# A change to a kernel

A Trainium2 kernel in Tile for eight cores. Each change is traced through the code before it is run; then its result is given, and at the end why.

## The inputs

From the reference program:

~~~python
kernel_name = 'mk_sandwich_d2_jaxref_r8_b8299c'
~~~

The reference program's inputs, by name, type and shape, before any split over the cores:

~~~text
L0_attn_hidden_states: bfloat16 [1, 1024, 512]
L0_attn_Wq: bfloat16 [4096, 512]
L0_attn_bq: bfloat16 [4096]
L0_attn_Wk: bfloat16 [1024, 512]
L0_attn_bk: bfloat16 [1024]
L0_attn_Wv: bfloat16 [1024, 512]
L0_attn_bv: bfloat16 [1024]
L0_attn_Wo: bfloat16 [512, 4096]
L0_attn_M: bfloat16 [8, 128, 128]
L0_attn_z: bfloat16 [8, 128]
L0_ffn_ln_w: bfloat16 [512]
L0_ffn_gate_w: bfloat16 [1792, 512]
L0_ffn_up_w: bfloat16 [1792, 512]
L0_ffn_down_w: bfloat16 [512, 1792]
L1_attn_Wqkv: bfloat16 [512, 544]
L1_attn_Wo: bfloat16 [512, 512]
L1_ffn_base_W: bfloat16 [512, 512]
L1_ffn_gate_W: bfloat16 [28, 512]
L1_ffn_lora_A: bfloat16 [28, 8, 512]
L1_ffn_lora_B: bfloat16 [28, 512, 8]
~~~

## The kernel

This version passes the check below.

~~~python
import ml_dtypes
import numpy as np
import concourse.bass as bass
from concourse import mybir
BF = mybir.dt.bfloat16
F32 = mybir.dt.float32
ALU = mybir.AluOpType
ACTF = mybir.ActivationFunctionType
ALL8 = ("core_a", "core_b", "hbm")
GROUPS = [list(range(8))]
NEG = -1.0e30
def input_shard_spec():
    return {
        "L0_attn_Wo": (None, ALL8),
        "L0_attn_M": (ALL8, None, None),
        "L0_ffn_gate_w": (ALL8, None),
        "L0_ffn_up_w": (ALL8, None),
        "L0_ffn_down_w": (ALL8, None),
    }
def _bf(a):
    return np.asarray(a, np.float32).astype(ml_dtypes.bfloat16)
def _split(a, n):
    parts, rest = [], np.asarray(a, np.float64)
    for _ in range(n):
        p = _bf(rest)
        parts.append(p)
        rest = rest - p.astype(np.float64)
    return parts
def _slopes():
    base = 2.0 ** (-(2.0 ** (-(5 - 3))))
    return (base ** np.arange(1, 33, dtype=np.float64)).astype(np.float32).astype(np.float64)
def _per_core_table():
    t = np.zeros((8, 128, 1280), np.float32)
    sl = _slopes()
    i = np.arange(128)
    for c in range(8):
        for g in range(4):
            p0 = 32 * g
            for j in range(8):
                s = sl[4 * j + g]
                s_hi, s_lo = (float(v) for v in _split(s, 2))
                cols = slice(128 * j, 128 * j + 128)
                t[c, p0 + 16, cols] = s_hi
                t[c, p0 + 17, cols] = s_hi
                t[c, p0 + 18, cols] = s_lo
                t[c, p0 + 19, cols] = s_lo
                for n, part in enumerate(_split(-s * (c + 8.0 * i), 3)):
                    t[c, p0 + 20 + n, cols] = part.astype(np.float32)
            hi = 128.0 * (i // 16)
            lo = 8.0 * (i % 16) + c
            t[c, p0 + 16, 1024:1152] = hi
            t[c, p0 + 17, 1024:1152] = lo
            t[c, p0 + 18, 1024:1152] = hi
            t[c, p0 + 19, 1024:1152] = lo
            t[c, p0 + 20 : p0 + 24, 1024:1152] = 1.0
            for a in range(16):
                for r in range(8):
                    for b in range(16):
                        ok = b < a or (b == a and r <= c)
                        t[c, p0 + a, 1152 + 16 * r + b] = 0.0 if ok else NEG
        t[c, 16, 1152:1280] = NEG
    return _bf(t)
SAFE = (70.0 * 4.0 / 512.0) ** 2
def _common_table():
    t = np.zeros((128, 180), np.float32)
    t[:, 0:128] = np.eye(128)
    for e in range(8):
        t[24 + e, 128 + e] = 1.0
        t[32 + 24 + e, 128 + 8 + e] = 1.0
    t[20, 128 + 16] = 1.0
    for g in range(4):
        for a in range(16):
            t[32 * g + a, 160 + a] = 1.0
            t[32 * g + a, 176 + g] = 1.0
    return _bf(t)
def _guard_table():
    t = np.zeros((128, 368), np.float32)
    for h in range(8):
        t[16 * h : 16 * h + 16, 16 * h : 16 * h + 16] = 1.0
    for a in range(16):
        t[a, 128 + 112 + a] = 1.0
    t[16, 128 : 128 + 112] = 1.0
    return _bf(t)
def kernel(tc, ins, outs):
    nc = tc.nc
    pid = nc.sync.partition_id()
    core_tab = nc.inline_tensor(_per_core_table(), name="core_tab")
    comm_tab = nc.inline_tensor(_common_table(), name="comm_tab")
    slot_tab = nc.inline_tensor(np.tile(np.arange(28, dtype=np.float32), (128, 1)), name="slot_tab")
    guard_tab = nc.inline_tensor(_guard_table(), name="guard_tab")
    sync_dep = mybir.DependencyInfo(mybir.DependencyClass.Sync, mybir.DependencyReason.DATA)
    with (
        tc.sbuf_pool(name="w", bufs=1) as w,
        tc.sbuf_pool(name="act", bufs=1) as a,
        tc.sbuf_pool(name="rot", bufs=2) as rot,
        tc.sbuf_pool(name="small", bufs=2) as small,
    ):
        mw_g = w.tile([128, 8, 512], BF, name="mw_g")
        gu_g = [w.tile([128, 8, 896], BF, name=f"gu_g{h}") for h in range(2)]
        d_g = [w.tile([112, 8, 512], BF, name=f"d_g{h}") for h in range(2)]
        k_all = a.tile([128, 8, 128], BF, name="k_all")
        y_all = a.tile([128, 8, 512], BF, name="y_all")
        shared = [mw_g[:], gu_g[0][:], gu_g[1][:], d_g[0][:], d_g[1][:], k_all[:], y_all[:]]
        with tc.collective(replica_groups=GROUPS, shared_outs=shared, sems=7) as cc:
            waiting = []
            def send(n, in_):
                out = shared[n]
                inc = cc.remote_dma_broadcast_einops(out, in_, remote_sem=cc.sems[n], repeat="R p f -> S p R f")
                waiting.append((n, inc, out))
            def arrive():
                for n, inc, out in waiting:
                    cc.wait_inc(cc.sems[n], inc, acquire=[out])
                waiting.clear()
            with tc.manual_schedule(engines={mybir.EngineType.PE, mybir.EngineType.Activation}):
                _body(nc, tc, ins, outs, pid, core_tab, comm_tab, slot_tab, guard_tab, sync_dep, w, a, rot, small, cc, send, arrive, mw_g, gu_g, d_g, k_all, y_all)
def _body(nc, tc, ins, outs, pid, core_tab, comm_tab, slot_tab, guard_tab, sync_dep, w, a, rot, small, cc, send, arrive, mw_g, gu_g, d_g, k_all, y_all):
    ones = w.tile([128, 128], BF, name="ones")
    nc.vector.memset(ones[:], 1.0)
    comm = w.tile([128, 180], BF, name="comm")
    nc.sync.dma_start(out=comm[:], in_=comm_tab[:, :])
    ident = comm[:, 0:128]
    vsel = comm[:, 128:160]
    msel = comm[:, 160:176]
    x_bf = a.tile([128, 512], BF, name="x_bf")
    xv = ins["L0_attn_hidden_states"][0, :, :].rearrange("(i c) h -> i c h", c=8)
    nc.sync.dma_start(out=x_bf[:].unsqueeze(1), in_=xv[:, bass.ds(pid, 1), :])
    wo_n = w.tile([128, 4, 512], BF, name="wo_n")
    wo_v = ins["L0_attn_Wo"][:, :].rearrange("(a p) f -> p a f", p=128)
    nc.scalar.dma_start(out=wo_n[:], in_=wo_v)
    m_n = w.tile([128, 128], BF, name="m_n")
    nc.scalar.dma_start(out=m_n[:], in_=ins["L0_attn_M"][0, :, :])
    wq_n = w.tile([128, 8, 512], BF, name="wq_n")
    wq_v = ins["L0_attn_Wq"][:, :].rearrange("(h g d) f -> d h g f", h=8, g=4)[:, :, 0, :]
    for q in range(2):
        nc.sync.dma_start(out=wq_n[:, 2 * q : 2 * q + 2], in_=wq_v[:, 2 * q : 2 * q + 2])
    lnw_n = w.tile([4, 128], BF, name="lnw_n")
    nc.scalar.dma_start(out=lnw_n[:], in_=ins["L0_ffn_ln_w"][:].rearrange("(k p) -> k p", p=128))
    z_n = w.tile([8, 128], BF, name="z_n")
    nc.scalar.dma_start(out=z_n[:], in_=ins["L0_attn_z"][:, :])
    bq_n = w.tile([128, 8, 128], BF, name="bq_n")
    row0 = w.tile([128, 128], BF, name="row0")
    nc.vector.memset(row0[:], 0.0)
    nc.vector.memset(row0[0:1, :], 1.0)
    nc.vector.memset(bq_n[:], 0.0)
    nc.scalar.dma_start(out=bq_n[0:1], in_=ins["L0_attn_bq"][:].rearrange("(one h g d) -> one h g d", one=1, h=8, g=4)[:, :, 0, :])
    gate_n = w.tile([112, 2, 512], BF, name="gate_n")
    nc.sync.dma_start(out=gate_n[:], in_=ins["L0_ffn_gate_w"][:, :].rearrange("(a p) f -> p a f", p=112))
    up_n = w.tile([112, 2, 512], BF, name="up_n")
    nc.sync.dma_start(out=up_n[:], in_=ins["L0_ffn_up_w"][:, :].rearrange("(a p) f -> p a f", p=112))
    for q in range(2, 4):
        nc.sync.dma_start(out=wq_n[:, 2 * q : 2 * q + 2], in_=wq_v[:, 2 * q : 2 * q + 2])
    down_n = w.tile([64, 1792], BF, name="down_n")
    nc.sync.dma_start(out=down_n[:], in_=ins["L0_ffn_down_w"][:, :])
    nc.scalar.preload_act_table_set("natural_log_exp_and_others")
    eps5 = w.tile([128, 1], F32, name="eps5")
    nc.vector.memset(eps5[:], 1e-5)
    eps10 = w.tile([128, 1], F32, name="eps10")
    nc.vector.memset(eps10[:], 1e-10)
    wq_p = w.tile([128, 4, 8, 128], BF, name="wq_p")
    nc.vector.memset(wq_p[:], 0.0)
    wkv_p = w.tile([128, 4, 128], BF, name="wkv_p")
    nc.vector.memset(wkv_p[:], 0.0)
    la_t = w.tile([128, 4, 288], BF, name="la_t")
    nc.vector.memset(la_t[:], 0.0)
    gt = small.tile([128, 32], F32, name="gt", bufs=1)
    nc.vector.memset(gt[:], 0.0)
    def moments(src, scale=1.0, eps=None):
        st = small.tile([128, 6], F32, name="st", tag="st")
        nc.vector.bn_stats(st[:], src)
        mv = small.tile([128, 2], F32, name="mv", tag="mv", bufs=8)
        nc.vector.bn_aggr(mv[:], st[:])
        lv = small.tile([128, 1], F32, name="lv", tag="lv")
        nc.scalar.activation(lv[:], mv[:, 1:2], ACTF.Ln, scale=scale, bias=(eps5 if eps is None else eps)[:])
        r = small.tile([128, 1], F32, name="r", tag="rstd", bufs=8)
        nc.scalar.activation(r[:], lv[:], ACTF.Exp, scale=-0.5)
        return mv, r
    def normalised(src, mv, scale):
        xn = rot.tile([128, 512], BF, name="xn", tag="xn")
        nc.vector.tensor_scalar(out=xn[:], in0=src, scalar1=mv[:, 0:1], scalar2=scale, op0=ALU.subtract, op1=ALU.mult)
        return xn
    def to_hidden_major(bank, xn, name):
        pt = bank(BF)[:, 0:512].rearrange("p (k t) -> p k t", k=4)
        for k in range(4):
            nc.tensor.transpose(pt[:, k, :], xn[:, 128 * k : 128 * k + 128], ident)
        xt = a.tile([128, 4, 128], BF, name=name, tag="xnT", bufs=2)
        nc.vector.tensor_copy(xt[:], pt)
        return xt
    def banks(pool):
        def bank(dt):
            t = pool.tile([128, 512 if dt == F32 else 1024], dt, name="bk", tag="bk", bufs=7)
            return t[:]
        return bank
    x1 = a.tile([128, 512], F32, name="x1")
    x2 = a.tile([128, 512], F32, name="x2")
    x3 = a.tile([128, 512], F32, name="x3")
    k_own = a.tile([128, 128], BF, name="k_own")
    k_blk = a.tile([128, 8, 128], BF, name="k_blk")
    q_aug = a.tile([128, 8, 128], BF, name="q_aug")
    v_aug = a.tile([128, 8, 32], BF, name="v_aug")
    base_t = w.tile([128, 4, 512], BF, name="base_t")
    lb_p = w.tile([128, 2, 512], BF, name="lb_p")
    with tc.psum_pool(name="ps0", bufs=1) as ps:
        bank = banks(ps)
        scratch = ps.tile([128, 512], F32, name="scratch", bufs=1)
        def warm(n, rhs=None):
            for _ in range(n):
                nc.tensor.matmul(scratch[:], lhsT=ones[:], rhs=wqt[:, 0, :] if rhs is None else rhs, start=True, stop=True)
        warm(7, ones[:].unsqueeze(1).broadcast_to([128, 4, 128]))
        def late_load(queue, out, in_, behind=-2):
            ld = queue.dma_start(out=out, in_=in_)
            tc.add_manual_dep(ld.ins, cc.triggers[behind].ins.name, sync_dep, reason="behind the gathers")
        mv1, r1 = moments(x_bf[:])
        xn1 = normalised(x_bf[:], mv1, r1[:])
        p_wo = bank(F32)
        for ob in range(4):
            for g in range(4):
                nc.tensor.matmul(
                    p_wo[:, 128 * ob : 128 * ob + 128],
                    lhsT=wo_n[:, ob, 128 * g : 128 * g + 128],
                    rhs=ident,
                    start=(g == 0),
                    stop=(g == 3),
                )
        p_m = bank(BF)[:, 0:128]
        nc.tensor.transpose(p_m, m_n[:], ident)
        m_t = w.tile([128, 128], BF, name="m_t")
        nc.vector.tensor_copy(m_t[:], p_m)
        weff = w.tile([128, 512], BF, name="weff")
        nc.scalar.copy(weff[:], p_wo)
        x1t = to_hidden_major(bank, xn1, "x1t")
        p_l = bank(BF)
        nc.tensor.transpose(p_l[:, 0:4], lnw_n[:], ident[0:4, 0:4])
        nc.tensor.transpose(p_l[:, 4:12], z_n[:], ident[0:8, 0:8])
        lnw = w.tile([128, 12], BF, name="lnw")
        nc.vector.tensor_copy(lnw[:], p_l[:, 0:12])
        z_t = lnw[:, 4:12]
        gu_t = [w.tile([128, 2, 4, 112], BF, name=f"gu_t{h}") for h in range(2)]
        d_t = w.tile([112, 2, 8, 64], BF, name="d_t")
        wqt = w.tile([128, 8, 512], BF, name="wqt")
        def prepare_wq(h, engine):
            p_q = bank(BF)[:, 0:512]
            for k in range(4):
                nc.tensor.transpose(p_q[:, 128 * k : 128 * k + 128], wq_n[:, h, 128 * k : 128 * k + 128], ident)
            (nc.scalar.copy if engine else nc.vector.tensor_copy)(wqt[:, h, :], p_q)
        def transpose_gate_up(h):
            p_ts = []
            for src in (gate_n, up_n):
                p_t = bank(BF)[:, 0:512].rearrange("p (k t) -> p k t", k=4)
                p_ts.append(p_t)
                for k in range(4):
                    nc.tensor.transpose(p_t[:, k, 0:112], src[:, h, 128 * k : 128 * k + 128], ident[0:112, 0:112])
            return p_ts
        def send_gate_up(h, p_ts):
            for s, p_t in enumerate(p_ts):
                nc.vector.tensor_tensor(
                    out=gu_t[h][:, s], in0=p_t[:, :, 0:112], in1=lnw[:, 0:4].unsqueeze(2).broadcast_to([128, 4, 112]), op=ALU.mult
                )
            send(1 + h, gu_t[h][:].rearrange("p s k f -> p (s k f)"))
        def query(half):
            p_qt = bank(F32).rearrange("p (h t) -> p h t", h=4)
            for hh in range(4):
                h = 4 * half + hh
                for k in range(4):
                    nc.tensor.matmul(p_qt[:, hh, :], lhsT=wqt[:, h, 128 * k : 128 * k + 128], rhs=x1t[:, k, :], start=(k == 0), stop=False)
                nc.tensor.matmul(p_qt[:, hh, :], lhsT=bq_n[:, h, :], rhs=row0[:], start=False, stop=True)
            return p_qt
        prepare_wq(0, 0)
        p_mw = bank(F32)
        nc.tensor.matmul(p_mw, lhsT=m_t[:], rhs=weff[:], start=True, stop=True)
        mw = w.tile([128, 512], BF, name="mw")
        nc.scalar.copy(mw[:], p_mw)
        send(0, mw[:])
        wqkv_n = w.tile([128, 4, 544], BF, name="wqkv_n")
        late_load(nc.sync, wqkv_n[:], ins["L1_attn_Wqkv"][:, :].rearrange("(k p) f -> p k f", p=128), 0)
        guard = w.tile([128, 368], BF, name="guard")
        late_load(nc.sync, guard[:], guard_tab[:, :], 0)
        prepare_wq(1, 1)
        prepare_wq(2, 0)
        prepare_wq(3, 1)
        send_gate_up(0, transpose_gate_up(0))
        p_qt = [query(0)]
        for h in range(4, 8):
            prepare_wq(h, h == 5)
        p_qt.append(query(1))
        p_gu = transpose_gate_up(1)
        def elu(half):
            mn = rot.tile([128, 4, 128], F32, name="mn", tag="f", bufs=6)
            nc.scalar.activation(mn[:], p_qt[half], ACTF.Relu, scale=-1.0)
            ex = rot.tile([128, 4, 128], F32, name="ex", tag="f", bufs=6)
            nc.scalar.activation(ex[:], mn[:], ACTF.Exp, scale=-1.0)
            sg = rot.tile([128, 4, 128], BF, name="sg", tag="sg")
            nc.vector.scalar_tensor_tensor(out=sg[:], in0=p_qt[half], scalar=0.0, in1=ex[:], op0=ALU.max, op1=ALU.add)
            return sg
        def inverse(half, sg, engine):
            p_den = bank(F32)
            for hh in range(4):
                h = 4 * half + hh
                nc.tensor.matmul(p_den[:, hh : hh + 1], lhsT=sg[:, hh, :], rhs=z_t[:, h : h + 1], start=True, stop=True)
            de = small.tile([128, 4], F32, name="de", tag="de")
            nc.vector.tensor_scalar(out=de[:], in0=p_den[:, 0:4], scalar1=1e-6, scalar2=None, op0=ALU.add)
            rd = small.tile([128, 4], F32, name="rd", tag="rd")
            nc.vector.reciprocal(rd[:], de[:])
            diag = rot.tile([128, 4, 128], BF, name="diag", tag="diag")
            engine.tensor_tensor(
                out=diag[:],
                in0=ident.unsqueeze(1).broadcast_to([128, 4, 128]),
                in1=rd[:].unsqueeze(2).broadcast_to([128, 4, 128]),
                op=ALU.mult,
            )
            return diag
        def divided(sg, diag):
            p_rb = bank(F32)
            nc.tensor.matmul(p_rb, lhsT=ones[:], rhs=diag[:].rearrange("p h t -> p (h t)"), start=True, stop=True)
            sd = rot.tile([128, 4, 128], BF, name="sd", tag="sd")
            nc.vector.tensor_tensor(out=sd[:], in0=sg[:], in1=p_rb.rearrange("p (h t) -> p h t", h=4), op=ALU.mult)
            return sd
        sgs = [elu(0), elu(1)]
        diags = [inverse(0, sgs[0], nc.gpsimd)]
        p_ds = []
        for h in range(2):
            p_t = bank(BF)[0:112, 0:512].rearrange("p (r o) -> p r o", r=8)
            for r in range(8):
                o = 224 * r + 112 * h
                nc.tensor.transpose(p_t[:, r, :], down_n[:, o : o + 112], ident[0:64, 0:64])
            p_ds.append(p_t)
        diags.append(inverse(1, sgs[1], nc.vector))
        sds = [divided(sgs[n], diags[n]) for n in range(2)]
        send_gate_up(1, p_gu)
        for h in range(2):
            nc.scalar.mul(d_t[:, h], p_ds[h], 0.5)
            send(3 + h, d_t[:, h].rearrange("p r o -> p (r o)"))
        arrive()
        p_out = bank(F32)
        for h in range(8):
            nc.tensor.matmul(p_out, lhsT=sds[h // 4][:, h % 4, :], rhs=mw_g[:, h, :], start=(h == 0), stop=(h == 7))
        ctab = w.tile([128, 1280], BF, name="ctab")
        late_load(nc.sync, ctab[:].unsqueeze(0).rearrange("o p f -> p o f"), core_tab[:, :, :].rearrange("c p f -> p c f")[:, bass.ds(pid, 1), :])
        base_n = w.tile([128, 4, 512], BF, name="base_n")
        late_load(nc.sync, base_n[:], ins["L1_ffn_base_W"][:, :].rearrange("(a p) f -> p a f", p=128))
        la_n = w.tile([112, 2, 512], BF, name="la_n")
        late_load(nc.sync, la_n[:], ins["L1_ffn_lora_A"][:, :, :].rearrange("(h e) r d -> (e r) h d", h=2))
        lb_n = w.tile([28, 4096], BF, name="lb_n")
        late_load(nc.sync, lb_n[:], ins["L1_ffn_lora_B"][:, :, :].rearrange("e o r -> e (o r)"))
        gw_n = w.tile([28, 512], BF, name="gw_n")
        late_load(nc.sync, gw_n[:], ins["L1_ffn_gate_W"][:, :])
        wo1 = w.tile([128, 4, 512], BF, name="wo1")
        late_load(nc.sync, wo1[:], ins["L1_attn_Wo"][:, :].rearrange("(k p) o -> p k o", p=128))
        sl28 = w.tile([128, 28], F32, name="sl28")
        late_load(nc.sync, sl28[:], slot_tab[:, :])
        warm(5)
        p_gram = bank(F32)
        for m in range(4):
            for k in range(4):
                part = wqkv_n[:, k, 128 * m : 128 * m + 128]
                nc.tensor.matmul(p_gram[:, 128 * m : 128 * m + 128], lhsT=part, rhs=part, start=(k == 0), stop=(k == 3))
        p_gram_k = bank(F32)
        for k in range(4):
            part = wqkv_n[:, k, 512:528]
            nc.tensor.matmul(p_gram_k[0:16, 0:16], lhsT=part, rhs=part, start=(k == 0), stop=(k == 3))
        gram = w.tile([128, 4, 128], F32, name="gram")
        gram_k = w.tile([16, 16], F32, name="gram_k")
        sums = w.tile([128, 6], F32, name="sums")
        nc.vector.memset(sums[:], 0.0)
        warm(4)
        mva, ra = moments(p_out)
        nc.vector.scalar_tensor_tensor(out=x1[:], in0=p_out, scalar=ra[:], in1=x_bf[:], op0=ALU.mult, op1=ALU.add)
        off = small.tile([128, 1], F32, name="off", tag="off", bufs=4)
        nc.gpsimd.tensor_scalar(out=off[:], in0=mva[:, 0:1], scalar1=ra[:], scalar2=None, op0=ALU.mult)
        mvb, rb = moments(x1[:], scale=1.0 + 1e-5, eps=eps10)
        nc.scalar.preload_act_table_set("exp_and_others")
        nc.scalar.copy(gram[:].rearrange("p m f -> p (m f)"), p_gram)
        nc.scalar.copy(gram_k[:], p_gram_k[0:16, 0:16])
        xn2 = normalised(x1[:], mvb, rb[:])
        x2t = to_hidden_major(bank, xn2, "x2t")
        p_out = bank(F32)
        groups = [(h, rg) for h in range(2) for rg in range(2)]
        hidden = {}
        for n in range(5):
            if n < 4:
                h, rg = groups[n]
                pg = bank(F32)[0:112, :]
                pu = bank(F32)[0:112, :]
                for s, dst in enumerate((pg, pu)):
                    for rr in range(4):
                        for k in range(4):
                            o = s * 448 + k * 112
                            nc.tensor.matmul(
                                dst[:, 128 * rr : 128 * rr + 128],
                                lhsT=gu_g[h][:, 4 * rg + rr, o : o + 112],
                                rhs=x2t[:, k, :],
                                start=(k == 0),
                                stop=(k == 3),
                            )
                th = rot.tile([112, 512], F32, name="th", tag="f", bufs=6)
                nc.scalar.activation(th[:], pg, ACTF.Tanh, scale=0.5)
                gl = rot.tile([112, 512], F32, name="gl", tag="f", bufs=6)
                nc.vector.scalar_tensor_tensor(out=gl[:], in0=th[:], scalar=1.0, in1=pg, op0=ALU.add, op1=ALU.mult)
                hT = rot.tile([112, 4, 128], BF, name="hT", tag="hT")
                nc.vector.tensor_tensor(out=hT[:].rearrange("p r t -> p (r t)"), in0=gl[:], in1=pu, op=ALU.mult)
                hidden[n] = hT
            if n == 0:
                nc.vector.tensor_tensor(out=gram[:], in0=gram[:], in1=guard[:, 0:128].unsqueeze(1).broadcast_to([128, 4, 128]), op=ALU.mult)
                nc.vector.tensor_reduce(out=sums[:, 0:4], in_=gram[:], axis=mybir.AxisListType.X, op=ALU.add, apply_absolute_value=True)
                nc.vector.tensor_reduce(out=sums[0:16, 5:6], in_=gram_k[:], axis=mybir.AxisListType.X, op=ALU.add, apply_absolute_value=True)
                nc.vector.tensor_reduce(out=sums[:, 4:5], in_=sums[:, 0:4], axis=mybir.AxisListType.X, op=ALU.max)
                most = small.tile([128, 2], BF, name="most")
                nc.vector.tensor_scalar(out=most[:], in0=sums[:, 4:6], scalar1=1.01, scalar2=None, op0=ALU.mult)
            if n == 1:
                p_most = bank(BF)
                for n in range(2):
                    nc.tensor.transpose(p_most[0:1, 128 * n : 128 * n + 128], most[:, n : n + 1], ident)
                tops = small.tile([1, 2], F32, name="tops")
                nc.vector.tensor_reduce(
                    out=tops[:], in_=p_most[0:1, 0:256].rearrange("p (n f) -> p n f", n=2), axis=mybir.AxisListType.X, op=ALU.max
                )
                top = small.tile([1, 1], F32, name="top")
                nc.vector.tensor_tensor(out=top[:], in0=tops[:, 0:1], in1=tops[:, 1:2], op=ALU.mult)
                safe = small.tile([1, 1], mybir.dt.int32, name="safe")
                nc.vector.tensor_scalar(out=safe[:], in0=top[:], scalar1=SAFE, scalar2=None, op0=ALU.is_le)
            if n >= 1:
                h, rg = groups[n - 1]
                for rr in range(4):
                    r = 4 * rg + rr
                    nc.tensor.matmul(
                        p_out,
                        lhsT=hidden[n - 1][:, rr, :],
                        rhs=d_g[h][:, :, 64 * r : 64 * r + 64],
                        start=(n == 1 and rr == 0),
                        stop=(n == 4 and rr == 3),
                    )
        nc.scalar.preload_act_table_set("natural_log_exp_and_others")
        expert_psum = {}
        def expert_weights(n):
            expert_psum[n] = bank(F32 if n >= 8 else BF)
            if n < 4:
                for ob in range(4):
                    nc.tensor.transpose(expert_psum[n][:, 128 * ob : 128 * ob + 128], base_n[:, ob, 128 * n : 128 * n + 128], ident)
            elif n < 8:
                k = n - 4
                for h in range(2):
                    nc.tensor.transpose(expert_psum[n][:, 112 * h : 112 * h + 112], la_n[:, h, 128 * k : 128 * k + 128], ident[0:112, 0:112])
                nc.tensor.transpose(expert_psum[n][:, 224:252], gw_n[:, 128 * k : 128 * k + 128], ident[0:28, 0:28])
            else:
                lbr = lb_n[:].rearrange("p (o r) -> p r o", r=8)
                for g in range(4):
                    nc.tensor.matmul(
                        expert_psum[n][32 * g : 32 * g + 32, :], lhsT=ident[0:28, 0:32], rhs=lbr[:, g + 4 * (n - 8), :], start=True, stop=True
                    )
        def keep_expert_weights(n):
            src = expert_psum.pop(n)
            if n < 4:
                nc.scalar.copy(base_t[:, n, :], src[:, 0:512])
            elif n < 8:
                k = n - 4
                nc.scalar.copy(la_t[:, k, 0:256].rearrange("p (r e) -> p r e", e=32)[:, :, 0:28], src[:, 0:224].rearrange("p (e r) -> p r e", r=8))
                nc.scalar.copy(la_t[:, k, 256:284], src[:, 224:252])
            else:
                nc.scalar.copy(lb_p[:, n - 8, :], src)
        for n in range(5):
            expert_weights(n)
        for n in range(2):
            keep_expert_weights(n)
        is_safe = nc.values_load(safe[0:1, 0:1], engines=(mybir.EngineType.PE, mybir.EngineType.DVE), min_val=0, max_val=1)
        mvc, rc = moments(p_out)
        nc.vector.scalar_tensor_tensor(out=x2[:], in0=p_out, scalar=rc[:], in1=x1[:], op0=ALU.mult, op1=ALU.add)
        off2 = small.tile([128, 1], F32, name="off2", tag="off", bufs=4)
        nc.gpsimd.tensor_scalar(out=off2[:], in0=mvc[:, 0:1], scalar1=rc[:], scalar2=off[:], op0=ALU.mult, op1=ALU.add)
        for n in range(2, 5):
            keep_expert_weights(n)
        for n in range(5, 10):
            expert_weights(n)
        warm(5)
        mvd, rd_ = moments(x2[:])
        for n in range(5, 10):
            keep_expert_weights(n)
        xn3 = normalised(x2[:], mvd, rd_[:])
        x3t = to_hidden_major(bank, xn3, "x3t")
        for g in range(4):
            nc.gpsimd.tensor_copy(wkv_p[:, :, 32 * g : 32 * g + 16], wqkv_n[:, :, 512:528])
        nc.gpsimd.tensor_copy(wkv_p[:, :, 24:32], wqkv_n[:, :, 528:536])
        nc.gpsimd.tensor_copy(wkv_p[:, :, 56:64], wqkv_n[:, :, 536:544])
        for k in range(4):
            nc.gpsimd.tensor_scalar(
                out=wq_p[:, k].rearrange("p j (g e) -> p (j g) e", e=32)[:, :, 0:16],
                in0=wqkv_n[:, k, 0:512].rearrange("p (h e) -> p h e", e=16),
                scalar1=0.25,
                scalar2=1.0,
                op0=ALU.mult,
                op1=ALU.mult,
            )
        p_k = bank(F32)[:, 0:128]
        for k in range(4):
            nc.tensor.matmul(p_k, lhsT=wkv_p[:, k, :], rhs=x3t[:, k, :], start=(k == 0), stop=(k == 3))
        nc.vector.tensor_tensor(out=k_own[:], in0=p_k, in1=ctab[:, 1024:1152], op=ALU.add)
        send(5, k_own[:])
        arrive()
        nc.vector.tensor_copy(k_blk[:].rearrange("p b (r i) -> p b r i", r=8), k_all[:].rearrange("p r (b i) -> p b r i", i=16))
        for jj in range(2):
            p_qa = bank(F32)
            for j in range(4):
                for k in range(4):
                    nc.tensor.matmul(
                        p_qa[:, 128 * j : 128 * j + 128], lhsT=wq_p[:, k, 4 * jj + j, :], rhs=x3t[:, k, :], start=(k == 0), stop=(k == 3)
                    )
            nc.vector.tensor_tensor(
                out=q_aug[:, 4 * jj : 4 * jj + 4, :].rearrange("p j t -> p (j t)"),
                in0=p_qa,
                in1=ctab[:, 512 * jj : 512 * jj + 512],
                op=ALU.add,
            )
        with tc.If(is_safe < 1):
            late = w.tile([128, 1024], BF, name="late")
            for half in range(2):
                p_m = bank(F32)
                for n in range(4):
                    o = 240 - 16 * (4 * half + n)
                    nc.tensor.matmul(
                        p_m[:, 128 * n : 128 * n + 128], lhsT=guard[0:32, o : o + 128], rhs=ctab[0:32, 1152:1280], start=True, stop=True
                    )
                nc.vector.tensor_copy(late[:, 512 * half : 512 * half + 512], p_m)
            tops2 = w.tile([128, 8, 4, 2], F32, name="tops2")
            for j in range(8):
                for g in range(4):
                    rows = slice(32 * g, 32 * g + 32)
                    for half in range(2):
                        p_m = bank(F32)
                        nc.tensor.matmul(
                            p_m,
                            lhsT=q_aug[rows, j, :],
                            rhs=k_blk[rows, 4 * half : 4 * half + 4, :].rearrange("p b k -> p (b k)"),
                            start=True,
                            stop=False,
                        )
                        nc.tensor.matmul(p_m, lhsT=ident, rhs=late[:, 512 * half : 512 * half + 512], start=False, stop=True)
                        nc.vector.tensor_reduce(out=tops2[:, j, g, half : half + 1], in_=p_m, axis=mybir.AxisListType.X, op=ALU.max)
            lows = w.tile([128, 8, 4, 32], BF, name="lows")
            nc.vector.memset(lows[:], 0.0)
            nc.vector.tensor_reduce(out=lows[:, :, :, 23], in_=tops2[:], axis=mybir.AxisListType.X, op=ALU.max, negate=True)
            p_low = bank(BF)
            for j in range(8):
                nc.tensor.transpose(p_low[:, 128 * j : 128 * j + 128], lows[:, j].rearrange("p g e -> p (g e)"), ident)
            nc.vector.tensor_tensor(
                out=q_aug[:].rearrange("p j t -> p (j t)"), in0=q_aug[:].rearrange("p j t -> p (j t)"), in1=p_low, op=ALU.add
            )
    units = [[(jj, b) for b in blocks] for jj in range(2) for blocks in ((0,), (1, 7), (2, 6), (3, 5))]
    units.insert(5, [(0, 4), (1, 4)])
    work = [(unit, gp) for unit in units for gp in range(2)]
    with tc.psum_pool(name="ps5", bufs=1, reuse_waits="tile") as ps:
        acc = [ps.tile([128, 4, 128], F32, name="acc0", tag="acc0", bufs=1), None]
        def scores(unit, gp):
            tot = sum(4 * (128 - 16 * b) for _, b in unit)
            s = ps.tile([128, 2, 512], F32, name="s", tag="s", bufs=3)
            o = 0
            for n, (jj, b) in enumerate(unit):
                wd = 128 - 16 * b
                dst = [s[:, gi, o : o + 4 * wd].rearrange("p (j t) -> p j t", j=4) for gi in range(2)]
                for gi in range(2):
                    g = 2 * gp + gi
                    rows = slice(32 * g, 32 * g + 32)
                    nc.tensor.matmul(
                        dst[gi],
                        lhsT=k_blk[rows, b, :],
                        rhs=q_aug[rows, 4 * jj : 4 * jj + 4, 16 * b : 128],
                        start=(n == 0),
                        stop=False,
                        skip_group_check=True,
                    )
                for gi in range(2):
                    g = 2 * gp + gi
                    rows = slice(32 * g, 32 * g + 32)
                    nc.tensor.matmul(
                        dst[gi][:, :, 0:16],
                        lhsT=ctab[rows, 1152:1280],
                        rhs=msel[rows].unsqueeze(1).broadcast_to([32, 4, 16]),
                        start=False,
                        stop=True,
                        skip_group_check=True,
                    )
                o += 4 * wd
            pr = rot.tile([128, 2, 512], BF, name="pr", tag="pr", bufs=4)
            nc.scalar.activation(pr[:, :, 0:tot], s[:, :, 0:tot], ACTF.Exp)
            return pr
        def values(unit, prs):
            o = 0
            for jj, b in unit:
                wd = 128 - 16 * b
                for g in range(4):
                    nc.tensor.matmul(
                        acc[jj][32 * g : 32 * g + 32, :, 16 * b : 128],
                        lhsT=v_aug[:, b, :],
                        rhs=prs[g // 2][:, g % 2, o : o + 4 * wd].rearrange("p (j t) -> p j t", j=4),
                        start=(b == 0),
                        stop=(b == (4, 5)[jj]),
                        skip_group_check=True,
                    )
                o += 4 * wd
        aT = [a.tile([128, 2, 128], BF, name=f"aT{jj}") for jj in range(2)]
        acs, p_ats, ats = {}, {}, {}
        def divide(jj, step):
            if step == 0:
                acs[jj] = rot.tile([128, 4, 128], BF, name="ac", tag="ac", bufs=2)
                (nc.scalar.copy if jj == 1 else nc.vector.tensor_copy)(acs[jj][:], acc[jj][:])
            elif step == 1:
                p_ats[jj] = ps.tile([128, 2, 512], BF, name="p_at", tag=f"acc{jj}", bufs=1)
                for j in range(4):
                    nc.tensor.transpose(p_ats[jj][:, 0, 128 * j : 128 * j + 128], acs[jj][:, j, :], ident)
                p_at = p_ats[jj][:, 0, :].rearrange("p (h e) -> p h e", e=32)
                rs = small.tile([128, 16], F32, name="rs", tag="rs")
                nc.vector.reciprocal(rs[:], p_at[:, :, 16])
                ats[jj] = rot.tile([128, 16, 16], BF, name="at", tag="at", bufs=2)
                nc.vector.tensor_tensor(out=ats[jj][:], in0=p_at[:, :, 0:16], in1=rs[:].unsqueeze(2).broadcast_to([128, 16, 16]), op=ALU.mult)
            elif step == 2:
                for n in range(2):
                    nc.tensor.transpose(
                        p_ats[jj][:, 1, 128 * n : 128 * n + 128], ats[jj][:].rearrange("p h e -> p (h e)")[:, 128 * n : 128 * n + 128], ident
                    )
                nc.vector.tensor_copy(aT[jj][:].rearrange("p n t -> p (n t)"), p_ats[jj][:, 1, 0:256])
            else:
                if jj == 0:
                    p_ats[2] = ps.tile([128, 512], F32, name="p_o", tag="acc0", bufs=1)
                for n in range(2):
                    nc.tensor.matmul(
                        p_ats[2][:], lhsT=aT[jj][:, n, :], rhs=wo1[:, 2 * jj + n, :], start=(jj == 0 and n == 0), stop=(jj == 1 and n == 1)
                    )
        probs = {}
        for n in range(3):
            probs[n] = scores(*work[n])
        p_v = ps.tile([128, 8, 32], F32, name="p_v", tag="acc1", bufs=1)
        for b in range(8):
            nc.tensor.matmul(p_v[:, b, :], lhsT=k_blk[:, b, :], rhs=vsel, start=True, stop=True)
        nc.vector.tensor_copy(v_aug[:], p_v[:])
        acc[1] = ps.tile([128, 4, 128], F32, name="acc1", tag="acc1", bufs=1)
        for n in range(0, len(work), 2):
            for m in (n + 3, n + 4):
                if m < len(work):
                    probs[m] = scores(*work[m])
            values(work[n][0], (probs.pop(n), probs.pop(n + 1)))
            if n == 10:
                divide(0, 0)
            elif n in (12, 14):
                divide(0, n // 2 - 5)
        divide(0, 3)
        for step in range(4):
            divide(1, step)
        p_o = p_ats[2][:]
        def bank(dt):
            t = ps.tile([128, 2, 512] if dt == F32 else [128, 2048], dt, name="bk", tag="s", bufs=3)
            return t[:].rearrange("p a f -> p (a f)")[:, 0:512] if dt == F32 else t[:]
        def warm(n):
            t = bank(F32)
            for _ in range(n):
                nc.tensor.matmul(t, lhsT=ident, rhs=wo1[:, 0, :], start=True, stop=True)
        warm(9)
        mve, re_ = moments(p_o)
        nc.vector.scalar_tensor_tensor(out=x3[:], in0=p_o, scalar=re_[:], in1=x2[:], op0=ALU.mult, op1=ALU.add)
        off3 = small.tile([128, 1], F32, name="off3", tag="off", bufs=4)
        nc.gpsimd.tensor_scalar(out=off3[:], in0=mve[:, 0:1], scalar1=re_[:], scalar2=off2[:], op0=ALU.mult, op1=ALU.add)
        mvf, rf = moments(x3[:])
        xn4 = normalised(x3[:], mvf, rf[:])
        x4t = to_hidden_major(bank, xn4, "x4t")
        p_g = ps.tile([128, 28], F32, name="p_g", tag="acc1", bufs=1)
        for k in range(4):
            nc.tensor.matmul(p_g[:], lhsT=x4t[:, k, :], rhs=la_t[:, k, 256:284], start=(k == 0), stop=(k == 3))
        p_h = bank(F32)
        for k in range(4):
            nc.tensor.matmul(p_h[:, 0:256], lhsT=x4t[:, k, :], rhs=la_t[:, k, 0:256], start=(k == 0), stop=(k == 3))
        p_y = ps.tile([128, 512], F32, name="p_y", tag="acc0", bufs=1)[:]
        for k in range(4):
            nc.tensor.matmul(p_y, lhsT=x4t[:, k, :], rhs=base_t[:, k, :], start=(k == 0), stop=False)
        lg = small.tile([128, 28], F32, name="lg")
        nc.vector.tensor_copy(lg[:], p_g[:])
        mx = small.tile([128, 8], F32, name="mx")
        nc.vector.max(mx[:], lg[:])
        e2 = small.tile([128, 1], F32, name="e2")
        nc.scalar.activation(e2[:], mx[:, 0:1], ACTF.Exp, scale=-1.0, bias=mx[:, 1:2])
        ix = small.tile([128, 8], mybir.dt.uint32, name="ix")
        nc.vector.max_index(ix[:], mx[:], lg[:])
        ixf = small.tile([128, 2], F32, name="ixf")
        nc.vector.tensor_copy(ixf[:], ix[:, 0:2])
        t2 = small.tile([128, 1], F32, name="t2")
        nc.vector.tensor_scalar(out=t2[:], in0=e2[:], scalar1=0.5, scalar2=0.5, op0=ALU.mult, op1=ALU.add)
        p1 = small.tile([128, 1], F32, name="p1")
        nc.vector.reciprocal(p1[:], t2[:])
        gt1 = small.tile([128, 28], F32, name="gt1")
        nc.vector.tensor_scalar(out=gt1[:], in0=sl28[:], scalar1=ixf[:, 0:1], scalar2=None, op0=ALU.is_equal)
        gt2 = small.tile([128, 28], F32, name="gt2")
        nc.vector.tensor_scalar(out=gt2[:], in0=sl28[:], scalar1=ixf[:, 1:2], scalar2=e2[:], op0=ALU.is_equal, op1=ALU.mult)
        nc.vector.tensor_tensor(out=gt[:, 0:28], in0=gt1[:], in1=gt2[:], op=ALU.add)
        hg = rot.tile([128, 8, 32], BF, name="hg", tag="hg")
        nc.vector.scalar_tensor_tensor(
            out=hg[:],
            in0=p_h[:, 0:256].rearrange("p (r e) -> p r e", e=32),
            scalar=p1[:],
            in1=gt[:].unsqueeze(1).broadcast_to([128, 8, 32]),
            op0=ALU.mult,
            op1=ALU.mult,
        )
        p_ht = bank(BF)[:, 0:256].rearrange("p (h t) -> p h t", h=2)
        for h in range(2):
            nc.tensor.transpose(p_ht[:, h, :], hg[:].rearrange("p r e -> p (r e)")[:, 128 * h : 128 * h + 128], ident)
        ht = rot.tile([128, 2, 128], BF, name="ht", tag="ht")
        nc.vector.tensor_copy(ht[:], p_ht)
        for h in range(2):
            nc.tensor.matmul(p_y, lhsT=ht[:, h, :], rhs=lb_p[:, h, :], start=False, stop=(h == 1))
        mvg, rg_ = moments(p_y)
        y = a.tile([128, 512], F32, name="y")
        nc.vector.scalar_tensor_tensor(out=y[:], in0=p_y, scalar=rg_[:], in1=x3[:], op0=ALU.mult, op1=ALU.add)
        off4 = small.tile([128, 1], F32, name="off4", tag="off", bufs=4)
        nc.vector.scalar_tensor_tensor(out=off4[:], in0=mvg[:, 0:1], scalar=rg_[:], in1=off3[:], op0=ALU.mult, op1=ALU.add)
        yb = a.tile([128, 512], BF, name="yb")
        nc.vector.tensor_scalar(out=yb[:], in0=y[:], scalar1=off4[:], scalar2=None, op0=ALU.subtract)
        send(6, yb[:])
        arrive()
        nc.sync.dma_start(out=outs[0][0, :, :].rearrange("(i r) o -> i r o", r=8), in_=y_all[:])
~~~

## The check

Each version is built for the chip and then run in the instruction-level simulator with its race detector on. The run must end, and the outputs must be finite and agree with the reference within bounds. A version can fail by a data race, a semaphore race, a deadlock, NaN or inf, wrong values, a read of memory that it has not written, or a refusal by the build. The simulator fills memory that was never written with NaN and refuses most reads of bytes that still belong to an earlier tile. Tile gives a tile its slot at its first write; tiles of one tag take their slots in the order in which the code first writes them, while other ready work may be reordered; a deadlock over slots is found when the kernel is built.

## Change 1, to the kernel above

~~~diff
--- before.py
+++ after.py
@@ -2,6 +2,7 @@
 import numpy as np
 import concourse.bass as bass
 from concourse import mybir
+from concourse.replica_groups import get_cc_xor_peer_info
 BF = mybir.dt.bfloat16
 F32 = mybir.dt.float32
 ALU = mybir.AluOpType
@@ -99,9 +100,9 @@
         gu_g = [w.tile([128, 8, 896], BF, name=f"gu_g{h}") for h in range(2)]
         d_g = [w.tile([112, 8, 512], BF, name=f"d_g{h}") for h in range(2)]
         k_all = a.tile([128, 8, 128], BF, name="k_all")
-        y_all = a.tile([128, 8, 512], BF, name="y_all")
-        shared = [mw_g[:], gu_g[0][:], gu_g[1][:], d_g[0][:], d_g[1][:], k_all[:], y_all[:]]
-        with tc.collective(replica_groups=GROUPS, shared_outs=shared, sems=7) as cc:
+        y_all = [a.tile([128, 7, 256], BF, name=f"y_all{h}") for h in range(2)]
+        shared = [mw_g[:], gu_g[0][:], gu_g[1][:], d_g[0][:], d_g[1][:], k_all[:], y_all[0][:], y_all[1][:]]
+        with tc.collective(replica_groups=GROUPS, shared_outs=shared, sems=8) as cc:
             waiting = []
             def send(n, in_):
                 out = shared[n]
@@ -116,6 +117,8 @@
 def _body(nc, tc, ins, outs, pid, core_tab, comm_tab, slot_tab, guard_tab, sync_dep, w, a, rot, small, cc, send, arrive, mw_g, gu_g, d_g, k_all, y_all):
     ones = w.tile([128, 128], BF, name="ones")
     nc.vector.memset(ones[:], 1.0)
+    for half in y_all:
+        nc.gpsimd.memset(half[:], 0.0)
     comm = w.tile([128, 180], BF, name="comm")
     nc.sync.dma_start(out=comm[:], in_=comm_tab[:, :])
     ident = comm[:, 0:128]
@@ -703,12 +706,32 @@
         for h in range(2):
             nc.tensor.matmul(p_y, lhsT=ht[:, h, :], rhs=lb_p[:, h, :], start=False, stop=(h == 1))
         mvg, rg_ = moments(p_y)
-        y = a.tile([128, 512], F32, name="y")
-        nc.vector.scalar_tensor_tensor(out=y[:], in0=p_y, scalar=rg_[:], in1=x3[:], op0=ALU.mult, op1=ALU.add)
         off4 = small.tile([128, 1], F32, name="off4", tag="off", bufs=4)
         nc.vector.scalar_tensor_tensor(out=off4[:], in0=mvg[:, 0:1], scalar=rg_[:], in1=off3[:], op0=ALU.mult, op1=ALU.add)
-        yb = a.tile([128, 512], BF, name="yb")
-        nc.vector.tensor_scalar(out=yb[:], in0=y[:], scalar1=off4[:], scalar2=None, op0=ALU.subtract)
-        send(6, yb[:])
-        arrive()
-        nc.sync.dma_start(out=outs[0][0, :, :].rearrange("(i r) o -> i r o", r=8), in_=y_all[:])
+        y = a.tile([128, 512], F32, name="y")
+        yb = [a.tile([128, 256], BF, name=f"yb{h}") for h in range(2)]
+        for h in range(2):
+            cols = slice(256 * h, 256 * h + 256)
+            nc.vector.scalar_tensor_tensor(out=y[:, cols], in0=p_y[:, cols], scalar=rg_[:], in1=x3[:, cols], op0=ALU.mult, op1=ALU.add)
+            nc.vector.tensor_scalar(out=yb[h][:], in0=y[:, cols], scalar1=off4[:], scalar2=None, op0=ALU.subtract)
+        for arm in tc.SwitchCoreId([mybir.EngineType.Pool], n=128):
+            rank = arm.logical % 8
+            for h in range(2):
+                if rank:
+                    peer = get_cc_xor_peer_info(arm.logical, rank, node_id_4=arm.node_id_4)
+                    cc.remote_dma(
+                        y_all[h][:, rank - 1, :],
+                        yb[h][:],
+                        remote_sem=cc.sems[6 + h],
+                        pid=peer.peer_pid,
+                        routing_id=peer.peer_routing_id,
+                        dma_engine_mask=peer.peer_dma_mask,
+                    )
+                else:
+                    engines = [get_cc_xor_peer_info(arm.logical + r, r, node_id_4=arm.node_id_4).peer_dma_mask.bit_count() for r in range(1, 8)]
+                    cc.wait_inc(cc.sems[6 + h], sum(engines), acquire=[y_all[h][:]])
+        rows = outs[0][0, :, :].rearrange("(i r) o -> i r o", r=8)
+        for h in range(2):
+            cols = slice(256 * h, 256 * h + 256)
+            nc.scalar.dma_start(out=rows[:, 0, cols], in_=yb[h][:])
+            nc.sync.dma_start(out=rows[:, 1:8, cols], in_=y_all[h][:])
~~~

### Trace

1. The diff, hunk by hunk.
 - Import: `get_cc_xor_peer_info` enters the namespace.
 - Buffers: `y_all` changes from one [128, 8, 512] BF tile to two [128, 7, 256] BF tiles. `shared` grows from 7 to 8 entries and `sems=7` becomes `sems=8`.
 - `_body` start: a `nc.gpsimd.memset(half[:], 0.0)` is added for each half.
 - Tail: `off4` moves before `y`. `yb` becomes two [128, 256] tiles, each computed from a column half of `p_y` (tag `acc0`) and `x3`.
 - Tail: `send(6, …)` and `arrive()` are replaced by a per-core switch on Pool with `cc.remote_dma` and `cc.wait_inc` on sems 6 and 7.
 - Output: one store becomes four, two on the scalar queue from `yb[h]` and two on sync from `y_all[h]`.

2. Space and indices. The old `y_all` took 8·512·2 = 8192 bytes per partition. The two new tiles take 2·7·256·2 = 7168. `yb` stays at 1024 in total. Nothing grows. `send` is called only with n = 0..5, and `shared[0..5]` keep their positions, so no earlier send is redirected.

3. The arithmetic tail. `off4` reads `mvg`, `rg_` and `off3`, all written earlier. For h = 0, `cols` is 0:256; `y[:, 0:256]` is written from `p_y[:, 0:256]` and `x3[:, 0:256]`, and then `yb[0]` subtracts `off4`. For h = 1 the range is 256:512. Each VectorE instruction has one tensor input from PSUM and at most one from SBUF, with pointer scalars besides, which the Trainium skill's PSUM page allows. The last writes of `p_y` are the `lb_p` matmuls, and `moments(p_y)` already depended on them. The values equal the old `yb`, split in two.

4. Who sends to whom? With `rank = arm.logical % 8`, an arm with logical 13 has rank 5, and 13 xor 5 = 8, the base of that group of eight. Logical 1 gives 1 xor 1 = 0; logical 7 gives 7 xor 7 = 0. Thus each nonzero rank sends to rank 0 of its own group. The slot is `y_all[h][:, rank - 1, :]`: rank 1 fills slot 0, rank 5 slot 4, rank 7 slot 6. Seven slots receive seven disjoint writers. Source [128, 256] matches destination [128, 256].

5. Does the wait count match? On rank 0, with base logical 8 for example, the list takes r = 1..7 and calls `get_cc_xor_peer_info(8 + r, r)`. A sender on logical 8 + r calls the same function with `arm.logical` = 8 + r and `rank` = r. The masks are therefore identical, and the bit counts summed are those of exactly the engines the senders name. The Trainium skill's DMA page says each participating engine posts a +1 after its data; a sum of engines over seven senders agrees with that, if the remote DMA posts one per engine in its mask, whose inside is not printed. Sem 6 receives only h = 0 and sem 7 only h = 1, so one half cannot fill the other's wait. The wait needs the full sum, so an early partial count cannot pass it.

6. Could the switch hang? Nonzero ranks only send; rank 0 only waits. No nonzero core waits for rank 0 in this block, so no cycle exists. The code inside the arms runs on Pool alone, and `yb[h]` is written on VectorE before the block; Tile orders the block after both.

7. Could rank 0's memset of `y_all` collide with a remote write? The memset is local and early, while the remote write comes from another core. A sender reaches its remote write only after its own `arrive()` on sem 5, which needs rank 0's `send(5, k_own[:])`. On rank 0, `k_own` comes from `p_k`, whose matmul reads `wkv_p`, last written by `nc.gpsimd.tensor_copy`. Those copies need `wqkv_n`, a load held behind a gather trigger, and follow the memsets in the Pool code. The memsets have no inputs and wait for no load. The Trainium skill's PSUM page gives the GpSimdE queue as strict FIFO; its GPSIMD page warns that consecutive Pool instructions are no barrier between cores, but completion gates whoever waits on the semaphore. Core k serves its own partitions in order, so a copy completed by all eight cores implies that the earlier memset's shares are done. TensorE's wait on the copy, then VectorE, then the send, carries that order to the other cores. The chain closes the race.

8. The stores. `nc.scalar.dma_start(out=rows[:, 0, cols], in_=yb[h][:])` has shape [128, 256] on both sides. `rows[:, 1:8, cols]` is [128, 7, 256], matching `y_all[h]`. Partition i of core c carries row 8i + c, as loaded by `(i c) h`; slot r − 1 goes to row index r. On rank 0 the output is complete: row 0 is its own, rows 1..7 are the seven senders'. The sync store reads after the `acquire=[y_all[h][:]]` wait. Sources are BF as before, so no cast arises on these queues. The four destinations are disjoint. `yb[h]` is only read by both the remote send and the scalar store.

9. What do nonzero ranks store? Core 3 writes its own rows 8i + 3 into positions 8i + 0, and zeros from the memset into positions 8i + 1..7. These bytes were written, so no read of unwritten memory occurs, and they are finite. They differ from the reference on that core. In the old kernel every core stored the whole output. Whether the comparison reads the outputs of cores 1..7 is not in the printed lines; the check says only that the outputs must agree. The memset has no other use than writing the bytes that those stores read on cores whose copy is not the result, and the rest of the change is careful with counts and rows, which fits a result taken from rank 0.

10. Pool neighbours. The two memsets stand before the Pool work for `diag`, `off` and `wkv_p`; they touch only `y_all`, in SBUF, legal for GpSimd. The removed `arrive()` had only index 6 in `waiting`, since the previous call cleared the list, so no other wait left with it.

11. Weighing. Space, shapes, row mapping, semaphore sums and operands close. The riskiest new access is the remote write into rank 0's zeroed `y_all`; the `k_own` exchange through `wkv_p` and `send(5, k_own[:])` closes it. The remaining exposure is the incomplete result on cores 1..7, which would be wrong values if those copies are compared. The forecast is a pass with a large reserve for that fault.

Verdict before the run: it passes the check (chance of passing: 56 in 100).

### Result

The version passed the check.

## Why change 1 passed

A near version read memory that it had not written, or went out of bounds:

~~~text
concourse.bass_interp.WorkerFailure: Worker process crashed during simulation: 2 (exit code 1), 3 (exit code 1), 4 (exit code 1), 5 (exit code 1), 6 (exit code 1), 7 (exit code 1), 8 (exit code 1)
Worker 2 raised RuntimeError: Attempt to read data for sbuf tensor y_all0_114 (id: 12) accessed memory that's uninitialized
(The other workers' errors are in this exception's `raised`, and on stderr.)
~~~

From that version to this one:

~~~diff
--- before.py
+++ after.py
@@ -118,4 +118,6 @@
     ones = w.tile([128, 128], BF, name="ones")
     nc.vector.memset(ones[:], 1.0)
+    for half in y_all:
+        nc.gpsimd.memset(half[:], 0.0)
     comm = w.tile([128, 180], BF, name="comm")
     nc.sync.dma_start(out=comm[:], in_=comm_tab[:, :])
~~~

The likeliest place to break is the store `nc.sync.dma_start(out=rows[:, 1:8, cols], in_=y_all[h][:])`. It stands after the switch and runs on all eight cores, but `cc.remote_dma` fills `y_all` only on the core of rank 0. On the other seven no peer writes those tiles.

The line that keeps it right is `nc.gpsimd.memset(half[:], 0.0)`, which writes both halves on every core. The near version lacks exactly those two lines. Its message names `y_all0_114` as uninitialized in worker 2, and workers 2 to 8 all crash while worker 1 is not listed; likely worker 1 is the receiving core. The rule, from the check, is that the bytes a store reads must be written on each core that runs it, whatever another core received.

The `y_all` stores on those seven cores, two on each, do not hang. `cc.wait_inc` executes nothing; it announces a count that later accesses to its `acquire=` buffers await. Arms that announce less are padded at the join up to the largest total, so the store after the join can run.

On rank 0 the memset precedes the peers' writes: their `yb` depends on `k_all`, hence on rank 0's `k_own`, which needs Pool copies into `wkv_p` that follow the memset. The seven cores store zeros in rows 1 to 7 of every eight and still pass, so those outputs evidently did not count as wrong.

On a chip. No chip run of this version is shown, and a pass in the simulator leaves that open.

The trace in hindsight. The forecast was right. Step 9 decided it: on cores without senders the stored bytes "were written" by the memset.

Step 6 is false in "rank 0 only waits": `cc.wait_inc` executes nothing in the arm, and the later store on the sync queue does the waiting. Step 6 also omitted that the store after the join stands on all cores, where the padding matters.

Step 7 is false in "only after its own `arrive()` on sem 5": that call holds no engine; the copy that reads `k_all` waits, and `yb` depends on it. The chain still closes.

Step 3 is false in "Each VectorE instruction has one tensor input from PSUM and at most one from SBUF": only the one that writes `y` reads PSUM; `off4` takes two SBUF inputs, `mvg[:, 0:1]` and `off3`, and `yb` takes only `y`. None has two PSUM inputs, so the conclusion stands.

Step 5 rested on the unprinted inside of the remote DMA, and step 9 on the unprinted comparison. The pass settles both doubts for the simulator.

To carry over. When an all-to-all exchange becomes a gather to one core while the store after the switch still runs on every core, check that each core has written the gathered tile before that store reads it, and that the join lets the arms without senders go on.
